# A change to a kernel

A Trainium2 kernel in Tile. Each change is traced through the code before it is run; then its result is given, and at the end why.

## The inputs

From the reference program:

~~~python
kernel_name = 'mk_xattn_ffn_d1_seqx_r4_61b588'
~~~

The reference program's inputs, by name, type and shape:

~~~text
x: float32 [4, 1024, 256]
ctx_1024: float32 [4, 77, 256]
fside_Bx16_0: float32 [4, 16]
L0_xattn_ln1_w: float32 [256]
L0_xattn_ln1_b: float32 [256]
L0_xattn_ln2_w: float32 [256]
L0_xattn_ln2_b: float32 [256]
L0_xattn_Wq: float32 [256, 1024]
L0_xattn_Wkv: float32 [256, 2048]
L0_xattn_Wout: float32 [1024, 256]
L0_ffn_Wr: float32 [256, 9]
L0_ffn_Wg: float32 [9, 256, 704]
L0_ffn_Wu: float32 [9, 256, 704]
L0_ffn_Wd: float32 [9, 704, 256]
~~~

## The kernel

This version passes the check below. Parts that the changes do not touch are left out, as marked.

~~~python
from contextlib import ExitStack, nullcontext
import concourse.bass as bass
import concourse.tile as tile
from concourse import mybir
from concourse.masks import make_identity
from concourse._compat import with_exitstack
F32 = mybir.dt.float32
F32R = mybir.dt.float32r
F16 = mybir.dt.float16
I32 = mybir.dt.int32
AF = mybir.ActivationFunctionType
ALU = mybir.AluOpType
AX = mybir.AxisListType
PSUM = bass.MemoryType.PSUM
P = 128
EPS = 1e-5
XS = 10
WS = 13
@with_exitstack
def kernel_body(
    ctx: ExitStack,
    tc: tile.TileContext,
# ... lines 23 to 37 left out
):
    nc = tc.nc
    V, S, G, T = nc.vector, nc.scalar, nc.gpsimd, nc.tensor
    B, N, D = x.shape
    J = ctx_in.shape[1]
    H = fside.shape[1]
    INNER = wq.shape[1]
    DH = INNER // H
    E, _, FF = wg.shape
    C = D // P
    NP = H // 2
    TB = 512
    NS = TB // P
    NB = B * N // TB
    BPB = N // TB
    TOK = B * N
    HJ = H * J
    NV = -(-HJ // P)
    VT = HJ - (NV - 1) * P
    NF = FF // P
    FT = FF - NF * P
    assert FT == 64 and DH == 64 and C == 2 and NB * NS * P == TOK
    ATT_SCALE = DH**-0.5
    HG = ((0, 6), (6, 12), (12, 16))
    FP = ((0, 256), (256, 512), (512, FF))
    NBLK = -(-(2 * TOK + E * (P - 1)) // P)
    ROW = D + E + 1
    x_v = x.flatten_outer_dims().rearrange("(b p s) d -> b p s d", p=P, s=NS)
    out_f = out.flatten_outer_dims()
    out_v = out_f.rearrange("(b p s) d -> b p s d", p=P, s=NS)
    kd = [[nc.dram_tensor(f"kd{b}{i}", (P, C, HJ), F32).ap() for i in range(2)] for b in range(B)]
    vd = [nc.dram_tensor(f"vd{b}", (HJ, 2 * D), F32).ap() for b in range(B)]
    cd = nc.dram_tensor("cd", (2, B, HJ), F32).ap()
    xg = nc.dram_tensor("xg", (E * TOK, ROW), F32).ap()
    const = ctx.enter_context(tc.tile_pool(name="const", bufs=1))
    wpool = ctx.enter_context(tc.tile_pool(name="wpool", bufs=1))
    stage = ExitStack()
    wst = stage.enter_context(tc.tile_pool(name="wst", bufs=2))
    ident = const.tile([P, P], F32, name="ident")
    make_identity(nc, ident)
    ident16 = const.tile([P, P], F16, name="ident16")
    V.tensor_copy(ident16, ident)
    ones16 = const.tile([P, P], F16, name="ones16")
    V.memset(ones16, 1.0)
    ones32 = const.tile([P, P], F32, name="ones32")
    V.memset(ones32, 1.0)
    tri16 = const.tile([P, P], F16, name="tri16")
# ... lines 85 to 88 left out
    onesr = const.tile([2, P], F32R, name="onesr")
    V.tensor_copy(onesr, ones32[:2])
    pcol = const.tile([P, 1], F32, name="pcol")
    G.iota(pcol, pattern=[[0, 1]], base=0, channel_multiplier=1, allow_small_or_imprecise_dtypes=True)
    tokf = const.tile([P, NB * NS], F32, name="tokf")
# ... lines 94 to 97 left out
    rank = const.tile([P, E], F32, name="rank")
    enum = const.tile([P, E], F32, name="enum")
    eoff = const.tile([P, E], F32, name="eoff")
# ... lines 101 to 104 left out
    wr_sb = const.tile([P, C, E], F32, name="wr_sb")
    lnwb = const.tile([P, 8], F32, name="lnwb")
    mcum = const.tile([P, E], F16, name="mcum")
    V.memset(mcum, 0.0)
    wmax = const.tile([P, 3 * E], F32, name="wmax")
    wmax2 = const.tile([P, 3 * E], F32, name="wmax2")
    wscl = const.tile([P, 3 * E], F32, name="wscl")
    winv = const.tile([P, 3 * E], F32, name="winv")
    wgu = wpool.tile([P, E, C, 2, 2 * FF], F16, name="wgu")
    def wgu_at(c, k, g, part):
        lo, hi = FP[k]
        n = hi - lo
        at = 4 * lo + part * 2 * n + g * n
        return c * 4 * FF + at, n
    def rsqrt(pool, v, k, name, n=P):
        t = pool.tile([P, k], F32, tag="rs_t", name=f"rst_{name}")
        r = pool.tile([P, k], F32, tag="rs_r", name=f"rsr_{name}")
        V.tensor_scalar(t[:n].bitcast(I32), v[:n].bitcast(I32), 1, None, ALU.logical_shift_right)
        V.tensor_scalar(
            r[:n].bitcast(I32), t[:n].bitcast(I32), -1.0, float(0x5F3759DF), ALU.mult, ALU.add
        )
        for _ in range(3):
            V.tensor_tensor(t[:n], r[:n], r[:n], ALU.mult)
            V.scalar_tensor_tensor(t[:n], t[:n], -0.5, v[:n], ALU.mult, ALU.mult)
            V.scalar_tensor_tensor(r[:n], t[:n], 1.5, r[:n], ALU.add, ALU.mult)
        return r
    with ExitStack() as su:
        sst = su.enter_context(tc.tile_pool(name="sst", bufs=2))
        s1 = su.enter_context(tc.tile_pool(name="s1", bufs=1))
        ps = su.enter_context(tc.tile_pool(name="ps_set", bufs=7, space=PSUM))
        def pst(name):
            return ps.tile([P, TB], F32, tag="p", name=name)
        kT = s1.tile([P, NP, B, J], F32, name="kT")
        kC = s1.tile([P, NP, B, J], F32, name="kC")
        vT = s1.tile([P, NP, B * J], F32, name="vT")
        wq_sb = s1.tile([P, C, INNER], F32, name="wq_sb")
        wqT = s1.tile([P, NP, D], F32, name="wqT")
        wo_sb = s1.tile([P, NP, D], F32, name="wo_sb")
        sc8 = s1.tile([P, NP, B], F32, name="sc8")
        cf = s1.tile([P, NP, B], F32, name="cf")
        hsel = s1.tile([P, NP, H], F32, name="hsel")
        with tc.tile_pool(name="s2", bufs=1) as s2:
            cx = s2.tile([P, B, D], F32, name="cx")
            nc.sync.dma_start(out=cx[:J], in_=ctx_in.rearrange("b j d -> j b d"))
            lnrow = s2.tile([8, P], F32, name="lnrow")
            for i, t in enumerate((ln1_w, ln1_b, ln2_w, ln2_b)):
                nc.sync.dma_start(out=lnrow[C * i : C * i + C, :], in_=t.rearrange("(c p) -> c p", p=P))
            wkv_sb = s2.tile([P, C, 2 * INNER], F32, name="wkv_sb")
            wkv_v = wkv.rearrange("(c p) f -> p c f", p=P)
            nc.sync.dma_start(out=wkv_sb[:, :, 0:INNER], in_=wkv_v[:, :, 0:INNER])
            nc.sync.dma_start(out=wq_sb, in_=wq.rearrange("(c p) f -> p c f", p=P))
            fs = s2.tile([P, B, NP, 2], F32, name="fs")
            nc.sync.dma_start(
                out=fs.rearrange("p b n t -> p (b n t)"),
                in_=fside.rearrange("b h -> (b h)").partition_broadcast(P),
            )
            nc.sync.dma_start(out=wkv_sb[:, :, INNER:], in_=wkv_v[:, :, INNER:])
            nc.sync.dma_start(out=wo_sb, in_=wout.rearrange("(n p) d -> p n d", p=P))
            nc.sync.dma_start(out=wr_sb, in_=wr.rearrange("(c p) e -> p c e", p=P))
            zrow = s2.tile([P, ROW], F32, name="zrow")
# ... lines 165 to 172 left out
            sh8 = s2.tile([P, NP, B], F32, name="sh8")
# ... lines 174 to 183 left out
            st = s2.tile([P, B, 6], F32, name="cst")
            mv = s2.tile([P, B, 2], F32, name="cmv")
# ... lines 186 to 188 left out
            ve = s2.tile([P, B], F32, name="cve")
# ... lines 190 to 196 left out
            cT = s2.tile([P, C, B * J], F32, name="cT")
# ... lines 198 to 214 left out
            qb = s2.tile([P, NP], F32, name="qb")
# ... lines 216 to 229 left out
            for n in range(NP):
                pw = pst(f"pw{n}")
                for c in range(C):
                    T.transpose(pw[:, c * P : (c + 1) * P], wq_sb[:, c, n * P : (n + 1) * P], ident)
                S.copy(wqT[:, n, :], pw[:, :D])
            for n in range(NP):
                pv = pst(f"pv{n}")
                for c in range(C):
                    T.matmul(
                        pv[:, : B * J], wkv_sb[:, c, INNER + n * P : INNER + (n + 1) * P], cT[:, c, :],
                        start=(c == 0), stop=(c == C - 1),
                    )
                S.copy(vT[:, n, :], pv[:, : B * J])
        with tc.tile_pool(name="s3", bufs=1) as s3:
            pc = pst("pc")
            for n in range(NP):
                T.matmul(
                    pc[:H, : B * J], hsel[:, n, :], kC[:, n].rearrange("p b j -> p (b j)"),
                    start=(n == 0), stop=(n == NP - 1),
                )
            chi = s3.tile([H, B * J], F32R, name="chi")
            clo = s3.tile([H, B * J], F32R, name="clo")
            S.copy(chi, pc[:H, : B * J])
            V.tensor_tensor(clo, pc[:H, : B * J], chi, ALU.subtract)
            for i, t in enumerate((chi, clo)):
                nc.sync.dma_start(
                    out=cd[i].rearrange("b (h j) -> h b j", h=H),
                    in_=t.bitcast(F32).rearrange("h (b j) -> h b j", b=B),
                )
        with tc.tile_pool(name="s3k", bufs=1) as s3:
            for c in range(C):
                khi = s3.tile([P, B, HJ], F32R, tag="khi", name=f"khi{c}")
                klo = s3.tile([P, B, HJ], F32R, tag="klo", name=f"klo{c}")
                w2 = lnwb[:, 2 * C + c : 2 * C + c + 1]
                for h in range(H):
                    rows = slice((h % 2) * DH, (h % 2) * DH + DH)
                    pk = pst(f"pkk{c}_{h}")
                    T.matmul(
                        pk[:, : B * J], wqT[rows, h // 2, c * P : (c + 1) * P],
                        kT[rows, h // 2].rearrange("p b j -> p (b j)"), start=True, stop=True,
                    )
                    pk3 = pk[:, : B * J].rearrange("p (b j) -> p b j", b=B)
                    cols = slice(h * J, (h + 1) * J)
                    S.activation(khi[:, :, cols], pk3, AF.Copy, scale=w2)
                    V.scalar_tensor_tensor(
                        klo[:, :, cols], pk3, w2, khi[:, :, cols], ALU.mult, ALU.subtract
                    )
                for b in range(B):
                    for i, t in enumerate((khi, klo)):
                        nc.sync.dma_start(out=kd[b][i][:, c, :], in_=t[:, b, :].bitcast(F32))
        with tc.tile_pool(name="s4", bufs=1) as s4:
            for g in range(-(-B * J // P)):
                r0, r1 = g * P, min((g + 1) * P, B * J)
                m = r1 - r0
                vs = s4.tile([P, H, 2 * D], F32R, tag="vs", name=f"vs{g}")
                for h in range(H):
                    rows = slice((h % 2) * DH, (h % 2) * DH + DH)
                    pv = pst(f"pvv{g}_{h}")
                    T.matmul(
                        pv[:m, :D], vT[rows, h // 2, r0:r1], wo_sb[rows, h // 2, :],
                        start=True, stop=True,
                    )
                    S.copy(vs[:m, h, :D], pv[:m, :D])
                    V.tensor_tensor(vs[:m, h, D:], pv[:m, :D], vs[:m, h, :D], ALU.subtract)
                for b in range(B):
                    a, z = max(r0, b * J), min(r1, (b + 1) * J)
                    if a < z:
                        nc.sync.dma_start(
                            out=vd[b].rearrange("(h j) d -> j h d", h=H)[a - b * J : z - b * J],
                            in_=vs[a - r0 : z - r0].bitcast(F32),
                        )
        for e in range(E):
            for g, w in enumerate((wg, wu, wd)):
                wv = w[e].rearrange("a b -> (a b)").rearrange("(p c f) -> p c f", p=P, c=C)
                for c, m in enumerate((wmax, wmax2)):
                    t = wst.tile([P, FF], F32, tag="wst", name=f"wm{e}_{g}_{c}")
                    nc.sync.dma_start(out=t, in_=wv[:, c])
                    V.tensor_reduce(
                        m[:, g * E + e : g * E + e + 1], t, AX.X, ALU.max,
                        apply_absolute_value=True,
                    )
        V.tensor_tensor(wmax, wmax, wmax2, ALU.max)
        pm = pst("pm")
        T.transpose(pm[: 3 * E, :P], wmax, ident)
        mrow = sst.tile([3 * E, 1], F32, name="mrow")
        V.tensor_reduce(mrow, pm[: 3 * E, :P], AX.X, ALU.max)
        V.tensor_scalar_max(mrow, mrow, float(2.0**-100))
        mdiag = sst.tile([3 * E, 3 * E], F32, name="mdiag")
# ... lines 318 to 328 left out
    def prepare_gate_up(e, g):
        w = (wg, wu)[g]
        scl = wscl[:, g * E + e : g * E + e + 1]
        flat = wgu[:, e].rearrange("p c h f -> p (c h f)")
        for c in range(C):
            t = wst.tile([P, FF], F32, tag="wst", name=f"wgu{e}_{g}_{c}")
            nc.sync.dma_start(out=t, in_=w[e, c * P : (c + 1) * P, :])
            for k in range(3):
                lo, hi = FP[k]
                a, n = wgu_at(c, k, g, 0)
                z, _ = wgu_at(c, k, g, 1)
                S.activation(flat[:, a : a + n], t[:, lo:hi], AF.Copy, scale=scl)
                V.scalar_tensor_tensor(
                    flat[:, z : z + n], t[:, lo:hi], scl, flat[:, a : a + n],
                    ALU.mult, ALU.subtract,
                )
    att = ExitStack()
    apool = att.enter_context(tc.tile_pool(name="apool", bufs=1))
    io = att.enter_context(tc.tile_pool(name="io", bufs=2))
    zp = att.enter_context(tc.tile_pool(name="zp", bufs=2))
    ep = att.enter_context(tc.tile_pool(name="ep", bufs=2))
    tp = att.enter_context(tc.tile_pool(name="tp", bufs=3))
    stat = att.enter_context(tc.tile_pool(name="stat", bufs=3))
    ps_s = att.enter_context(tc.tile_pool(name="ps_s", bufs=3, space=PSUM))
    ps_t = att.enter_context(tc.tile_pool(name="ps_t", bufs=2, space=PSUM))
    ps_o = att.enter_context(tc.tile_pool(name="ps_o", bufs=1, space=PSUM))
    ps_m = att.enter_context(tc.tile_pool(name="ps_m", bufs=2, space=PSUM))
    def load_batch(b):
        ks = []
        for g, (h0, h1) in enumerate(HG):
            cols = slice(h0 * J, h1 * J)
            n = (h1 - h0) * J
            t = apool.tile([P, 2, C, n], F32R, tag=f"k{g}", name=f"k{b}_{g}")
            for i in range(2):
                nc.sync.dma_start(out=t[:, i].bitcast(F32), in_=kd[b][i][:, :, cols])
            ct = apool.tile([2, n], F32R, tag=f"c{g}", name=f"c{b}_{g}")
            nc.sync.dma_start(out=ct.bitcast(F32), in_=cd[:, b, cols])
            ks.append((t, ct))
        v = apool.tile([P, NV, 2 * D], F32R, tag="v", name=f"v{b}")
        nc.sync.dma_start(
            out=v[:, : NV - 1].bitcast(F32),
            in_=vd[b][: (NV - 1) * P].rearrange("(n p) d -> p n d", p=P),
        )
        nc.sync.dma_start(out=v[:VT, NV - 1].bitcast(F32), in_=vd[b][(NV - 1) * P :])
        return ks, v
    def load_block(b):
        xt = io.tile([P, NS, D], F32, tag="x", bufs=3, name=f"x{b}")
        nc.sync.dma_start(out=xt, in_=x_v[b])
        st = stat.tile([P, NS, 6], F32, tag="bn", name=f"bn{b}")
        mv = stat.tile([P, NS, 2], F32, tag="mv", name=f"mv{b}")
        for s in range(NS):
            V.bn_stats(st[:, s, :], xt[:, s, :])
            V.bn_aggr(mv[:, s, :], st[:, s, :])
        ve = stat.tile([P, NS], F32, tag="ve", name=f"ve{b}")
        V.tensor_scalar(ve, mv[:, :, 1], 1.0 + EPS, EPS * EPS, ALU.mult, ALU.add)
        r = rsqrt(stat, ve, NS, f"a{b}")
        sc = stat.tile([P, NS, 2], F32, tag="sc", name=f"sc{b}")
        V.tensor_copy(sc[:, :, 0], r)
        V.scalar_tensor_tensor(sc[:, :, 1], mv[:, :, 0], -1.0, r, ALU.mult, ALU.mult)
        return xt, sc
    def queries(b, s, blk):
        xt, sc = blk
        nm = f"{b}_{s}"
        z = zp.tile([P, D], F32, tag="z", bufs=1, name=f"z{nm}")
        S.activation(z, xt[:, s, :], AF.Identity, bias=sc[:, s, 1:2], scale=sc[:, s, 0:1])
        pz = ps_m.tile([P, TB], F32, tag="m", name=f"pz{nm}")
        for c in range(C):
            T.transpose(pz[:, c * P : (c + 1) * P], z[:, c * P : (c + 1) * P], ident)
        zh = zp.tile([P, D], F32R, tag="zh", name=f"zh{nm}")
        zl = zp.tile([P, D], F32R, tag="zl", name=f"zl{nm}")
        S.copy(zh, pz[:, :D])
        V.tensor_tensor(zl, pz[:, :D], zh, ALU.subtract)
        return zh, zl
    def scores(b, s, zhl, ks):
        zh, zl = zhl
        nm = f"{b}_{s}"
        ex = ep.tile([P, HJ], F32, tag="ex", name=f"ex{nm}")
        mx = stat.tile([P, H], F32, tag="mx", name=f"mx{nm}")
        sm = stat.tile([P, H], F32, tag="sm", name=f"sm{nm}")
        rs = stat.tile([P, H], F32, tag="rs", name=f"rs{nm}")
        for g, (h0, h1) in enumerate(HG):
            n = (h1 - h0) * J
            kt, ct = ks[g]
            pg = ps_s.tile([P, TB], F32, tag="s", name=f"ps{nm}_{g}")
            T.matmul(pg[:, :n], onesr, ct, start=True, stop=False)
            for c in range(C):
                cc = slice(c * P, (c + 1) * P)
                T.matmul(pg[:, :n], zh[:, cc], kt[:, 0, c, :], start=False, stop=False)
                T.matmul(pg[:, :n], zh[:, cc], kt[:, 1, c, :], start=False, stop=False)
                T.matmul(pg[:, :n], zl[:, cc], kt[:, 0, c, :], start=False, stop=(c == C - 1))
            V.tensor_reduce(
                mx[:, h0:h1], pg[:, :n].rearrange("p (h j) -> p h j", j=J), AX.X, ALU.max,
                negate=True,
            )
            for h in range(h0, h1):
                S.activation(
                    ex[:, h * J : (h + 1) * J], pg[:, (h - h0) * J : (h - h0 + 1) * J], AF.Exp,
                    bias=mx[:, h : h + 1], accum_out=sm[:, h : h + 1],
                )
            V.reciprocal(rs[:, h0:h1], sm[:, h0:h1])
            ex3 = ex[:, h0 * J : h1 * J].rearrange("p (h j) -> p h j", j=J)
            G.tensor_tensor(
                ex3, ex3, rs[:, h0:h1].unsqueeze(2).to_broadcast([P, h1 - h0, J]), ALU.mult
            )
        return ex
    def values(b, s, ex, v, blk):
        xt, _ = blk
        nm = f"{b}_{s}"
        po = ps_o.tile([P, 2 * D], F32, tag="o", name=f"po{nm}")
        halves = []
        for q in range(0, NV, 4):
            k = min(4, NV - q)
            ah = tp.tile([P, 4, P], F32R, tag="ah", name=f"ah{nm}_{q}")
            al = tp.tile([P, 4, P], F32R, tag="al", name=f"al{nm}_{q}")
            pt = ps_t.tile([P, 4, P], F32, tag="t", name=f"pt{nm}_{q}")
            for i in range(k):
                j = q + i
                m = P if j < NV - 1 else VT
                T.transpose(pt[:m, i, :], ex[:, j * P : j * P + m], ident)
            parts = [(P, slice(0, k))]
            if q + k == NV and VT < P:
                parts = [(P, slice(0, k - 1)), (VT, slice(k - 1, k))]
            for m, a in parts:
                S.copy(ah[:m, a], pt[:m, a])
                V.tensor_tensor(al[:m, a], pt[:m, a], ah[:m, a], ALU.subtract)
            halves.append((ah, al))
        for j in range(NV):
            m = P if j < NV - 1 else VT
            ah, al = halves[j // 4]
            T.matmul(po, ah[:m, j % 4], v[:m, j, :], start=(j == 0), stop=False)
            T.matmul(po[:, :D], al[:m, j % 4], v[:m, j, :D], start=False, stop=(j == NV - 1))
        t = zp.tile([P, D], F32, tag="pb", name=f"pb{nm}")
        S.copy(t, po[:, D:])
        G.tensor_tensor(t, t, xt[:, s, :], ALU.add)
        V.tensor_tensor(xt[:, s, :], po[:, :D], t, ALU.add)
    def first(p, k, name):
        V.tensor_tensor(p, p, rank.unsqueeze(1).to_broadcast([P, k, E]), ALU.mult)
        top = stat.tile([P, k], F32, tag="top", name=f"top{name}")
        V.tensor_reduce(top, p, AX.X, ALU.max)
        V.tensor_tensor(p, p, top.unsqueeze(2).to_broadcast([P, k, E]), ALU.is_equal)
    def dispatch(b, s0, k, x1):
        nm = f"{b}_{s0}"
        wide = [P, k, E]
        def small(name, shape=(P, k), dt=F32):
            return stat.tile(list(shape), dt, tag=f"r_{name}", bufs=2, name=f"r_{name}{nm}")
        def over(t):
            return t.unsqueeze(2).to_broadcast(wide)
        st, mv, ve = small("st", (P, k, 6)), small("mv2", (P, k, 2)), small("ve2")
        for i in range(k):
            V.bn_stats(st[:, i, :], x1[:, s0 + i, :])
            V.bn_aggr(mv[:, i, :], st[:, i, :])
        V.tensor_scalar_add(ve, mv[:, :, 1], EPS)
        r = rsqrt(stat, ve, k, f"f{nm}")
        sc, bi = small("sc2"), small("bi2")
        V.tensor_scalar_mul(sc, r, float(2**XS))
        V.scalar_tensor_tensor(bi, mv[:, :, 0], -1.0, sc, ALU.mult, ALU.mult)
        pr = ps_m.tile([P, TB], F32, tag="m", name=f"pr{nm}")
        rows = []
        for i in range(k):
            s = s0 + i
            xs = zp.tile([P, D], F32, tag="xs", name=f"xs{nm}_{i}")
            S.activation(xs, x1[:, s, :], AF.Identity, bias=bi[:, i : i + 1], scale=sc[:, i : i + 1])
            row = tp.tile([P, ROW], F32, tag="row", bufs=4, name=f"row{nm}_{i}")
            r16 = row[:, :D].bitcast(F16)
            S.copy(r16[:, :D], xs)
            G.tensor_tensor(r16[:, D:], xs, r16[:, :D], ALU.subtract)
            V.tensor_copy(row[:, ROW - 1 :], tokf[:, b * NS + s : b * NS + s + 1])
            rows.append(row)
            px = ps_m.tile([P, TB], F32, tag="m", name=f"px{nm}_{i}")
            for c in range(C):
                T.transpose(px[:, c * P : (c + 1) * P], xs[:, c * P : (c + 1) * P], ident)
            xT = zp.tile([P, D], F32, tag="xT", name=f"xT{nm}_{i}")
            S.copy(xT, px[:, :D])
            for c in range(C):
                T.matmul(
                    pr[:, i * E : (i + 1) * E], xT[:, c * P : (c + 1) * P], wr_sb[:, c, :],
                    start=(c == 0), stop=(c == C - 1),
                )
        lg = pr[:, : k * E].rearrange("p (s e) -> p s e", s=k)
        mx, pb = small("mx"), small("pb", wide)
        V.tensor_reduce(mx, lg, AX.X, ALU.max)
        V.tensor_tensor(pb, lg, over(mx), ALU.subtract)
        S.activation(pb, pb, AF.Exp, scale=float(2.0**-XS))
        sm, rs = small("sm"), small("rs")
        V.tensor_reduce(sm, pb, AX.X, ALU.add)
        V.reciprocal(rs, sm)
        V.tensor_tensor(pb, pb, over(rs), ALU.mult)
        m1, o1 = small("m1"), small("o1", wide)
        V.tensor_reduce(m1, pb, AX.X, ALU.max)
        V.tensor_tensor(o1, pb, over(m1), ALU.is_equal)
        first(o1, k, f"{nm}a")
        rest = small("rest", wide)
        V.scalar_tensor_tensor(rest, o1, -2.0, pb, ALU.mult, ALU.add)
# ... lines 522 to 531 left out
        pp = ps_m.tile([P, TB], F32, tag="m", name=f"pp{nm}")
# ... lines 533 to 540 left out
        at, ati = small("at", (P, 2, k)), small("ati", (P, 2, k), I32)
# ... lines 542 to 546 left out
        if b == 0 and s0 == 0:
# ... lines 548 to 550 left out
            pq = ps_m.tile([P, TB], F32, tag="m", name="pcand")
            T.transpose(pq[:E, :P], cand, ident)
            cmax = small("cmax", (E, 1))
            V.tensor_reduce(cmax, pq[:E, :P], AX.X, ALU.max)
            crow = small("crow", (E, P))
            V.tensor_copy(crow, cmax.to_broadcast([E, P]))
            nc.sync.dma_start(
                out=xg.rearrange("(e r) w -> e r w", r=TOK)[:, 0:P, ROW - 1 :].rearrange("e r w -> e (r w)"),
                in_=crow,
            )
        both, rb = small("both"), small("rb")
        V.tensor_tensor(o1, o1, o2, ALU.add)
        V.tensor_tensor(o1, o1, pb, ALU.mult)
        V.tensor_tensor(both, m1, m2, ALU.add)
        V.reciprocal(rb, both)
        for i in range(k):
            V.tensor_scalar_mul(rows[i][:, D : D + E], o1[:, i, :], rb[:, i : i + 1])
            for c in range(2):
                G.indirect_dma_start(
                    out=xg, out_offset=bass.IndirectOffsetOnAxis(ap=ati[:, c, i : i + 1], axis=0),
                    in_=rows[i], in_offset=None, bounds_check=E * TOK - 1, oob_is_err=True,
                )
    batch = load_batch(0)
    blk = load_block(0)
    zhl = queries(0, 0, blk)
    late = None
    todo = []
    subs = [(b, s) for b in range(NB) for s in range(NS)]
    x1s = {}
    prep = [(e, g) for e in range(E) for g in range(2)]
    for i, (b, s) in enumerate(subs):
        x1s[b] = blk[0]
        ex = scores(b, s, zhl, batch[0])
        cur = (b, s, ex, batch[1], blk)
        if i + 1 < len(subs):
            b2, s2 = subs[i + 1]
            if s2 == 0:
                if b2 % BPB == 0:
                    pass
                blk = load_block(b2)
            zhl = queries(b2, s2, blk)
        if late is not None:
            values(*late)
            lb, ls = late[0], late[1]
            if ls == NS - 1:
                nc.sync.dma_start(out=out_v[lb], in_=x1s[lb])
                if lb < NB - 1:
                    dispatch(lb, 0, NS, x1s[lb])
            if lb == NB - 1 and ls == 1:
                dispatch(lb, 0, 2, x1s[lb])
            if lb == NB - 1 and ls == 2:
                dispatch(lb, 2, 1, x1s[lb])
        if i + 1 < len(subs) and subs[i + 1][1] == 0 and subs[i + 1][0] % BPB == 0:
            batch = load_batch(subs[i + 1][0] // BPB)
        if i % 2 == 1 or i == len(subs) - 1:
            n = 2 if i == len(subs) - 3 else 1
            for _ in range(n):
                if prep:
                    prepare_gate_up(*prep.pop(0))
        late = cur
    values(*late)
    nc.sync.dma_start(out=out_v[NB - 1], in_=x1s[NB - 1])
    dispatch(NB - 1, NS - 1, 1, x1s[NB - 1])
    while prep:
        prepare_gate_up(*prep.pop(0))
    att.close()
    stage.close()
    epool = ctx.enter_context(tc.tile_pool(name="epool", bufs=1))
    wsd = ctx.enter_context(tc.tile_pool(name="wsd", bufs=2))
    xp = ctx.enter_context(tc.tile_pool(name="xp", bufs=3))
    hp = ctx.enter_context(tc.tile_pool(name="hp", bufs=2))
    htp = ctx.enter_context(tc.tile_pool(name="htp", bufs=3))
    yp = ctx.enter_context(tc.tile_pool(name="yp", bufs=3))
    ps_g = ctx.enter_context(tc.tile_pool(name="ps_g", bufs=4, space=PSUM))
    ps_h = ctx.enter_context(tc.tile_pool(name="ps_h", bufs=2, space=PSUM))
    ps_x = ctx.enter_context(tc.tile_pool(name="ps_x", bufs=1, space=PSUM))
    ps_d = ctx.enter_context(tc.tile_pool(name="ps_d", bufs=1, space=PSUM))
    plan = ExitStack()
    pp_ = plan.enter_context(tc.tile_pool(name="plan", bufs=1))
    def ptile(name, shape, dt=F32):
        return pp_.tile(list(shape), dt, name=name)
    NQ = 6
    pn = ps_x.tile([P, TB], F32, tag="x", name="pn")
# ... lines 634 to 653 left out
    q = ptile("q", (P, NQ))
    def pick(dst, table, name):
        t = ptile(f"pk_{name}", (P, E))
        V.tensor_tensor(t, own, table, ALU.mult)
        V.tensor_reduce(dst, t, AX.X, ALU.add)
# ... lines 659 to 677 left out
    pq = ps_d.tile([P, TB], F32, tag="d", name="pq")
    T.matmul(pq[:, : NQ * NBLK], ones32, qd.rearrange("p a b -> p (a b)"), start=True, stop=True)
    tab = epool.tile([P, NQ, NBLK], F32, name="tab")
    V.tensor_copy(tab, pq[:, : NQ * NBLK].rearrange("p (a b) -> p a b", a=NQ))
    tabi = epool.tile([P, 2, NBLK], I32, name="tabi")
# ... lines 683 to 685 left out
    own_w = epool.tile([P, NBLK, E], F32, name="own_w")
# ... lines 687 to 696 left out
    wdt = epool.tile([P, E, NF + 1, 2 * D], F16, name="wdt")
    G.memset(wdt[64:P, :, NF, D:], 0.0)
    for e in range(E):
        t = wsd.tile([P, NF + 1, D], F32, tag="wst", name=f"wd{e}")
# ... lines 701 to 712 left out
    last_load, last_mm = [None], [None]
    def behind(ins):
        return nullcontext() if ins is None else tc.issue_after(getattr(ins, "ins", ins))
    def fetch(b):
        with behind(last_load[0]):
            first_row = nc.sync.value_load(tabi[0:1, 1, b : b + 1], min_val=0, max_val=E * TOK - P)
        row = xp.tile([P, ROW], F32, tag="row", name=f"row{b}")
        last_load[0] = nc.sync.dma_start(out=row, in_=xg[bass.ds(first_row, P), :])
        idx = xp.tile([P, 1], I32, tag="idx", bufs=6, name=f"idx{b}")
        V.tensor_copy(idx, row[:, ROW - 1 :])
        cwt = xp.tile([P, E], F32, tag="cwt", name=f"cwt{b}")
        wt = xp.tile([P, 1], F32, tag="wt", bufs=6, name=f"wt{b}")
        V.tensor_tensor(cwt, row[:, D : D + E], own_w[:, b, :], ALU.mult)
        V.tensor_reduce(wt, cwt, AX.X, ALU.add)
        px = ps_x.tile([P, 2 * C, P], F16, tag="x", name=f"px{b}")
# ... lines 728 to 730 left out
        xT = xp.tile([P, 2 * C, P], F16, tag="xT", name=f"xT{b}")
# ... lines 732 to 735 left out
    def gate_up(b, fx, h, k):
        xT, ev, _, _ = fx
        lo, hi = FP[k]
        n = hi - lo
        pg = ps_g.tile([P, TB], F32, tag="g", name=f"pg{b}_{k}")
# ... lines 741 to 749 left out
        sl = hp.tile([P, 256], F32, tag="sl", name=f"sl{b}_{k}")
# ... lines 751 to 756 left out
    def turn(b, h):
        hh = htp.tile([P, NF + 1, P], F16, tag="hh", name=f"hh{b}")
        hl = htp.tile([P, NF, P], F16, tag="hl", name=f"hl{b}")
        for q0, k in ((0, 4), (4, 2)):
            pt = ps_h.tile([P, 4, P], F32, tag="h", name=f"ph{b}_{q0}")
            for i in range(k):
                T.transpose(pt[:, i, :], h[:, (q0 + i) * P : (q0 + i + 1) * P], ident)
            S.copy(hh[:, q0 : q0 + k], pt[:, :k])
            w = min(k, NF - q0)
            V.tensor_tensor(hl[:, q0 : q0 + w], pt[:, :w], hh[:, q0 : q0 + w], ALU.subtract)
            if w < k:
                V.tensor_tensor(hh[FT:, NF], pt[FT:, k - 1], hh[FT:, NF], ALU.subtract)
        return hh, hl
    def down(b, fx, hhl):
        _, ev, idx, wt = fx
        hh, hl = hhl
        pd = ps_d.tile([P, 2 * D], F32, tag="d", name=f"pd{b}")
        for f in range(NF):
            T.matmul(pd, hh[:, f], wdt[:, bass.ds(ev, 1), f, :], start=(f == 0), stop=False)
            T.matmul(pd[:, :D], hl[:, f], wdt[:, bass.ds(ev, 1), f, :D], start=False, stop=False)
        T.matmul(pd, hh[:, NF], wdt[:, bass.ds(ev, 1), NF, :], start=False, stop=True)
        t = yp.tile([P, D], F32, tag="t", name=f"t{b}")
        y = yp.tile([P, D], F32, tag="y", name=f"y{b}")
        S.activation(t, pd[:, D:], AF.Copy, scale=wt)
        V.scalar_tensor_tensor(y, pd[:, :D], wt, t, ALU.mult, ALU.add)
        G.indirect_dma_start(
            out=out_f, out_offset=bass.IndirectOffsetOnAxis(ap=idx, axis=0), in_=y, in_offset=None,
            bounds_check=TOK - 1, oob_is_err=True, compute_op=ALU.add,
        )
    nxt = fetch(0)
    old = None
    for b in range(NBLK):
        fx = nxt
        h = hp.tile([P, (NF + 1) * P], F32, tag="h", name=f"h{b}")
# ... lines 791 to 802 left out
_INS = [
# ... lines 804 to 808 left out
_OUTS = [((4, 1024, 256), "float32")]
def kernel(**inputs):
# ... lines 811 to 817 left out
    for name in _INS:
        a = _np.ascontiguousarray(inputs[name])
        arrays[f"in_{name}_dram"] = a
        args.append(nc.dram_tensor(f"in_{name}_dram", a.shape, _mybir.dt.from_np(a.dtype), kind="ExternalInput").ap())
    for i, (shape, dtype) in enumerate(_OUTS):
        dt = _mybir.dt.from_np(_np.dtype(dtype))
        args.append(nc.dram_tensor(f"out_{i}_dram", shape, dt, kind="ExternalOutput").ap())
# ... lines 825 to 830 left out
~~~

## The check

Each version is built for the chip and then run in the instruction-level simulator with its race detector on. The run must end, and the outputs must be finite and agree with the reference within bounds. A version can fail by a data race, a semaphore race, a deadlock, NaN or inf, wrong values, a read of memory that it has not written, or a refusal by the build. The simulator fills memory that was never written with NaN and refuses most reads of bytes that still belong to an earlier tile. Tile gives a tile its slot at its first write; tiles of one tag take their slots in the order in which the code first writes them, while other ready work may be reordered; a deadlock over slots is found when the kernel is built. The race detector takes semaphore waits and drains, with what follows from them, as order. Queue order serves between TensorE's matmuls and transposes, except in the row-tile case below; on another engine it does not order a compute instruction's write after an earlier compute instruction's read, whatever the distance. It also counts as data races, when nothing orders them, two engines on one PSUM bank and 32-partition quadrant, reads included; two matmuls from different row tiles of one tiling mode into one bank and quadrant; and two Pool instructions in which different Q7 cores both read or both write the same 16 partitions, the cores being counted from each operand's start partition. A wait on an engine's compute instruction covers its earlier compute instructions. Most reads of SBUF or PSUM bytes last written under another tensor's name are refused, padding included.

## Change 1, to the kernel above

~~~diff
--- before.py
+++ after.py
@@ -65,8 +65,8 @@
     x_v = x.flatten_outer_dims().rearrange("(b p s) d -> b p s d", p=P, s=NS)
     out_f = out.flatten_outer_dims()
     out_v = out_f.rearrange("(b p s) d -> b p s d", p=P, s=NS)
-    kd = [[nc.dram_tensor(f"kd{b}{i}", (P, C, HJ), F32).ap() for i in range(2)] for b in range(B)]
-    vd = [nc.dram_tensor(f"vd{b}", (HJ, 2 * D), F32).ap() for b in range(B)]
+    kd = [nc.dram_tensor(f"kd{b}", (P, C, HJ), F32).ap() for b in range(B)]
+    vd = [nc.dram_tensor(f"vd{b}", (HJ, D), F32).ap() for b in range(B)]
     cd = nc.dram_tensor("cd", (2, B, HJ), F32).ap()
     xg = nc.dram_tensor("xg", (E * TOK, ROW), F32).ap()
     const = ctx.enter_context(tc.tile_pool(name="const", bufs=1))
@@ -135,9 +135,7 @@
         def pst(name):
             return ps.tile([P, TB], F32, tag="p", name=name)
         kT = s1.tile([P, NP, B, J], F32, name="kT")
-        kC = s1.tile([P, NP, B, J], F32, name="kC")
         vT = s1.tile([P, NP, B * J], F32, name="vT")
-        wq_sb = s1.tile([P, C, INNER], F32, name="wq_sb")
         wqT = s1.tile([P, NP, D], F32, name="wqT")
         wo_sb = s1.tile([P, NP, D], F32, name="wo_sb")
         sc8 = s1.tile([P, NP, B], F32, name="sc8")
@@ -145,6 +143,8 @@
         hsel = s1.tile([P, NP, H], F32, name="hsel")
         with tc.tile_pool(name="s2", bufs=1) as s2:
             cx = s2.tile([P, B, D], F32, name="cx")
+            kC = s2.tile([P, NP, B, J], F32, name="kC")
+            wq_sb = s2.tile([P, C, INNER], F32, name="wq_sb")
             nc.sync.dma_start(out=cx[:J], in_=ctx_in.rearrange("b j d -> j b d"))
             lnrow = s2.tile([8, P], F32, name="lnrow")
             for i, t in enumerate((ln1_w, ln1_b, ln2_w, ln2_b)):
@@ -240,15 +240,14 @@
                         start=(c == 0), stop=(c == C - 1),
                     )
                 S.copy(vT[:, n, :], pv[:, : B * J])
-        with tc.tile_pool(name="s3", bufs=1) as s3:
             pc = pst("pc")
             for n in range(NP):
                 T.matmul(
                     pc[:H, : B * J], hsel[:, n, :], kC[:, n].rearrange("p b j -> p (b j)"),
                     start=(n == 0), stop=(n == NP - 1),
                 )
-            chi = s3.tile([H, B * J], F32R, name="chi")
-            clo = s3.tile([H, B * J], F32R, name="clo")
+            chi = s2.tile([H, B * J], F32R, name="chi")
+            clo = s2.tile([H, B * J], F32R, name="clo")
             S.copy(chi, pc[:H, : B * J])
             V.tensor_tensor(clo, pc[:H, : B * J], chi, ALU.subtract)
             for i, t in enumerate((chi, clo)):
@@ -256,10 +255,9 @@
                     out=cd[i].rearrange("b (h j) -> h b j", h=H),
                     in_=t.bitcast(F32).rearrange("h (b j) -> h b j", b=B),
                 )
-        with tc.tile_pool(name="s3k", bufs=1) as s3:
+        with tc.tile_pool(name="s3", bufs=1) as s3:
             for c in range(C):
-                khi = s3.tile([P, B, HJ], F32R, tag="khi", name=f"khi{c}")
-                klo = s3.tile([P, B, HJ], F32R, tag="klo", name=f"klo{c}")
+                ks = s3.tile([P, B, HJ], F32, tag="ks", bufs=2, name=f"ks{c}")
                 w2 = lnwb[:, 2 * C + c : 2 * C + c + 1]
                 for h in range(H):
                     rows = slice((h % 2) * DH, (h % 2) * DH + DH)
@@ -270,18 +268,17 @@
                     )
                     pk3 = pk[:, : B * J].rearrange("p (b j) -> p b j", b=B)
                     cols = slice(h * J, (h + 1) * J)
-                    S.activation(khi[:, :, cols], pk3, AF.Copy, scale=w2)
-                    V.scalar_tensor_tensor(
-                        klo[:, :, cols], pk3, w2, khi[:, :, cols], ALU.mult, ALU.subtract
-                    )
+                    if h % 2:
+                        V.tensor_scalar_mul(ks[:, :, cols], pk3, w2)
+                    else:
+                        S.activation(ks[:, :, cols], pk3, AF.Copy, scale=w2)
                 for b in range(B):
-                    for i, t in enumerate((khi, klo)):
-                        nc.sync.dma_start(out=kd[b][i][:, c, :], in_=t[:, b, :].bitcast(F32))
-        with tc.tile_pool(name="s4", bufs=1) as s4:
+                    nc.sync.dma_start(out=kd[b][:, c, :], in_=ks[:, b, :])
+        with tc.tile_pool(name="s4", bufs=2) as s4:
             for g in range(-(-B * J // P)):
                 r0, r1 = g * P, min((g + 1) * P, B * J)
                 m = r1 - r0
-                vs = s4.tile([P, H, 2 * D], F32R, tag="vs", name=f"vs{g}")
+                vs = s4.tile([P, H, D], F32, tag="vs", name=f"vs{g}")
                 for h in range(H):
                     rows = slice((h % 2) * DH, (h % 2) * DH + DH)
                     pv = pst(f"pvv{g}_{h}")
@@ -289,14 +286,16 @@
                         pv[:m, :D], vT[rows, h // 2, r0:r1], wo_sb[rows, h // 2, :],
                         start=True, stop=True,
                     )
-                    S.copy(vs[:m, h, :D], pv[:m, :D])
-                    V.tensor_tensor(vs[:m, h, D:], pv[:m, :D], vs[:m, h, :D], ALU.subtract)
+                    if h % 2:
+                        V.tensor_copy(vs[:m, h, :], pv[:m, :D])
+                    else:
+                        S.copy(vs[:m, h, :], pv[:m, :D])
                 for b in range(B):
                     a, z = max(r0, b * J), min(r1, (b + 1) * J)
                     if a < z:
                         nc.sync.dma_start(
                             out=vd[b].rearrange("(h j) d -> j h d", h=H)[a - b * J : z - b * J],
-                            in_=vs[a - r0 : z - r0].bitcast(F32),
+                            in_=vs[a - r0 : z - r0],
                         )
         for e in range(E):
             for g, w in enumerate((wg, wu, wd)):
@@ -353,24 +352,33 @@
     ps_t = att.enter_context(tc.tile_pool(name="ps_t", bufs=2, space=PSUM))
     ps_o = att.enter_context(tc.tile_pool(name="ps_o", bufs=1, space=PSUM))
     ps_m = att.enter_context(tc.tile_pool(name="ps_m", bufs=2, space=PSUM))
-    def load_batch(b):
+    def load_keys(b):
         ks = []
         for g, (h0, h1) in enumerate(HG):
             cols = slice(h0 * J, h1 * J)
             n = (h1 - h0) * J
-            t = apool.tile([P, 2, C, n], F32R, tag=f"k{g}", name=f"k{b}_{g}")
-            for i in range(2):
-                nc.sync.dma_start(out=t[:, i].bitcast(F32), in_=kd[b][i][:, :, cols])
+            kh = apool.tile([P, C, n], F32R, tag=f"kh{g}", name=f"kh{b}_{g}")
+            kl = apool.tile([P, C, n], F32R, tag=f"kl{g}", name=f"kl{b}_{g}")
+            nc.sync.dma_start(out=kl.bitcast(F32), in_=kd[b][:, :, cols])
+            S.copy(kh, kl.bitcast(F32))
+            V.tensor_tensor(kl, kl.bitcast(F32), kh, ALU.subtract)
             ct = apool.tile([2, n], F32R, tag=f"c{g}", name=f"c{b}_{g}")
             nc.sync.dma_start(out=ct.bitcast(F32), in_=cd[:, b, cols])
-            ks.append((t, ct))
-        v = apool.tile([P, NV, 2 * D], F32R, tag="v", name=f"v{b}")
+            ks.append((kh, kl, ct))
+        return ks
+    def load_values(b):
+        vh = apool.tile([P, NV, D], F32R, tag="vh", name=f"vh{b}")
+        vl = apool.tile([P, NV, D], F32R, tag="vl", name=f"vl{b}")
         nc.sync.dma_start(
-            out=v[:, : NV - 1].bitcast(F32),
+            out=vl[:, : NV - 1].bitcast(F32),
             in_=vd[b][: (NV - 1) * P].rearrange("(n p) d -> p n d", p=P),
         )
-        nc.sync.dma_start(out=v[:VT, NV - 1].bitcast(F32), in_=vd[b][(NV - 1) * P :])
-        return ks, v
+        nc.sync.dma_start(out=vl[:VT, NV - 1].bitcast(F32), in_=vd[b][(NV - 1) * P :])
+        for m, a, z in ((P, 0, 5), (P, 5, NV - 1), (VT, NV - 1, NV)):
+            raw = vl[:m, a:z].bitcast(F32)
+            S.copy(vh[:m, a:z], raw)
+            G.tensor_tensor(vl[:m, a:z], raw, vh[:m, a:z], ALU.subtract)
+        return vh, vl
     def load_block(b):
         xt = io.tile([P, NS, D], F32, tag="x", bufs=3, name=f"x{b}")
         nc.sync.dma_start(out=xt, in_=x_v[b])
@@ -408,14 +416,14 @@
         rs = stat.tile([P, H], F32, tag="rs", name=f"rs{nm}")
         for g, (h0, h1) in enumerate(HG):
             n = (h1 - h0) * J
-            kt, ct = ks[g]
+            kh, kl, ct = ks[g]
             pg = ps_s.tile([P, TB], F32, tag="s", name=f"ps{nm}_{g}")
             T.matmul(pg[:, :n], onesr, ct, start=True, stop=False)
             for c in range(C):
                 cc = slice(c * P, (c + 1) * P)
-                T.matmul(pg[:, :n], zh[:, cc], kt[:, 0, c, :], start=False, stop=False)
-                T.matmul(pg[:, :n], zh[:, cc], kt[:, 1, c, :], start=False, stop=False)
-                T.matmul(pg[:, :n], zl[:, cc], kt[:, 0, c, :], start=False, stop=(c == C - 1))
+                T.matmul(pg[:, :n], zh[:, cc], kh[:, c, :], start=False, stop=False)
+                T.matmul(pg[:, :n], zh[:, cc], kl[:, c, :], start=False, stop=False)
+                T.matmul(pg[:, :n], zl[:, cc], kh[:, c, :], start=False, stop=(c == C - 1))
             V.tensor_reduce(
                 mx[:, h0:h1], pg[:, :n].rearrange("p (h j) -> p h j", j=J), AX.X, ALU.max,
                 negate=True,
@@ -434,7 +442,8 @@
     def values(b, s, ex, v, blk):
         xt, _ = blk
         nm = f"{b}_{s}"
-        po = ps_o.tile([P, 2 * D], F32, tag="o", name=f"po{nm}")
+        vh, vl = v
+        po = ps_o.tile([P, D], F32, tag="o", name=f"po{nm}")
         halves = []
         for q in range(0, NV, 4):
             k = min(4, NV - q)
@@ -455,12 +464,10 @@
         for j in range(NV):
             m = P if j < NV - 1 else VT
             ah, al = halves[j // 4]
-            T.matmul(po, ah[:m, j % 4], v[:m, j, :], start=(j == 0), stop=False)
-            T.matmul(po[:, :D], al[:m, j % 4], v[:m, j, :D], start=False, stop=(j == NV - 1))
-        t = zp.tile([P, D], F32, tag="pb", name=f"pb{nm}")
-        S.copy(t, po[:, D:])
-        G.tensor_tensor(t, t, xt[:, s, :], ALU.add)
-        V.tensor_tensor(xt[:, s, :], po[:, :D], t, ALU.add)
+            T.matmul(po, ah[:m, j % 4], vh[:m, j, :], start=(j == 0), stop=False)
+            T.matmul(po, ah[:m, j % 4], vl[:m, j, :], start=False, stop=False)
+            T.matmul(po, al[:m, j % 4], vh[:m, j, :], start=False, stop=(j == NV - 1))
+        V.tensor_tensor(xt[:, s, :], po, xt[:, s, :], ALU.add)
     def first(p, k, name):
         V.tensor_tensor(p, p, rank.unsqueeze(1).to_broadcast([P, k, E]), ALU.mult)
         top = stat.tile([P, k], F32, tag="top", name=f"top{name}")
@@ -482,13 +489,16 @@
         sc, bi = small("sc2"), small("bi2")
         V.tensor_scalar_mul(sc, r, float(2**XS))
         V.scalar_tensor_tensor(bi, mv[:, :, 0], -1.0, sc, ALU.mult, ALU.mult)
-        pr = ps_m.tile([P, TB], F32, tag="m", name=f"pr{nm}")
+        yield
         rows = []
+        lgs = small("lgs", wide)
         for i in range(k):
+            if i == 2:
+                yield
             s = s0 + i
             xs = zp.tile([P, D], F32, tag="xs", name=f"xs{nm}_{i}")
             S.activation(xs, x1[:, s, :], AF.Identity, bias=bi[:, i : i + 1], scale=sc[:, i : i + 1])
-            row = tp.tile([P, ROW], F32, tag="row", bufs=4, name=f"row{nm}_{i}")
+            row = tp.tile([P, ROW], F32, tag="row", bufs=6, name=f"row{nm}_{i}")
             r16 = row[:, :D].bitcast(F16)
             S.copy(r16[:, :D], xs)
             G.tensor_tensor(r16[:, D:], xs, r16[:, :D], ALU.subtract)
@@ -501,10 +511,12 @@
             S.copy(xT, px[:, :D])
             for c in range(C):
                 T.matmul(
-                    pr[:, i * E : (i + 1) * E], xT[:, c * P : (c + 1) * P], wr_sb[:, c, :],
+                    px[:, D : D + E], xT[:, c * P : (c + 1) * P], wr_sb[:, c, :],
                     start=(c == 0), stop=(c == C - 1),
                 )
-        lg = pr[:, : k * E].rearrange("p (s e) -> p s e", s=k)
+            V.tensor_copy(lgs[:, i, :], px[:, D : D + E])
+        yield
+        lg = lgs
         mx, pb = small("mx"), small("pb", wide)
         V.tensor_reduce(mx, lg, AX.X, ALU.max)
         V.tensor_tensor(pb, lg, over(mx), ALU.subtract)
@@ -564,53 +576,62 @@
         V.tensor_tensor(both, m1, m2, ALU.add)
         V.reciprocal(rb, both)
         for i in range(k):
+            if i:
+                yield
             V.tensor_scalar_mul(rows[i][:, D : D + E], o1[:, i, :], rb[:, i : i + 1])
             for c in range(2):
                 G.indirect_dma_start(
                     out=xg, out_offset=bass.IndirectOffsetOnAxis(ap=ati[:, c, i : i + 1], axis=0),
                     in_=rows[i], in_offset=None, bounds_check=E * TOK - 1, oob_is_err=True,
                 )
-    batch = load_batch(0)
+    keys, vals = load_keys(0), load_values(0)
     blk = load_block(0)
     zhl = queries(0, 0, blk)
     late = None
-    todo = []
     subs = [(b, s) for b in range(NB) for s in range(NS)]
-    x1s = {}
     prep = [(e, g) for e in range(E) for g in range(2)]
+    steps = []
+    def advance():
+        if steps and next(steps[0], steps) is steps:
+            steps.pop(0)
+    def finish(late):
+        values(*late)
+        b, s, _, _, (x1, _) = late
+        if s == NS - 1:
+            nc.sync.dma_start(out=out_v[b], in_=x1)
+        if b < NB - 1:
+            if s == NS - 1:
+                steps.append(dispatch(b, 0, NS, x1))
+        elif s:
+            a, k = ((0, 2), (2, 1), (3, 1))[s - 1]
+            steps.append(dispatch(b, a, k, x1))
     for i, (b, s) in enumerate(subs):
-        x1s[b] = blk[0]
-        ex = scores(b, s, zhl, batch[0])
-        cur = (b, s, ex, batch[1], blk)
+        fresh = s == 0 and b % BPB == 0 and i > 0
+        if fresh:
+            finish(late)
+            late = None
+            vals = load_values(b // BPB)
+        ex = scores(b, s, zhl, keys)
+        cur = (b, s, ex, vals, blk)
         if i + 1 < len(subs):
             b2, s2 = subs[i + 1]
             if s2 == 0:
+                blk = load_block(b2)
                 if b2 % BPB == 0:
-                    pass
-                blk = load_block(b2)
+                    keys = load_keys(b2 // BPB)
             zhl = queries(b2, s2, blk)
         if late is not None:
-            values(*late)
-            lb, ls = late[0], late[1]
-            if ls == NS - 1:
-                nc.sync.dma_start(out=out_v[lb], in_=x1s[lb])
-                if lb < NB - 1:
-                    dispatch(lb, 0, NS, x1s[lb])
-            if lb == NB - 1 and ls == 1:
-                dispatch(lb, 0, 2, x1s[lb])
-            if lb == NB - 1 and ls == 2:
-                dispatch(lb, 2, 1, x1s[lb])
-        if i + 1 < len(subs) and subs[i + 1][1] == 0 and subs[i + 1][0] % BPB == 0:
-            batch = load_batch(subs[i + 1][0] // BPB)
-        if i % 2 == 1 or i == len(subs) - 1:
-            n = 2 if i == len(subs) - 3 else 1
-            for _ in range(n):
-                if prep:
-                    prepare_gate_up(*prep.pop(0))
+            finish(late)
+        advance()
+        if b == NB - 1:
+            advance()
+            advance()
+        if i >= 6 and prep and (i % 3 or i % 2):
+            prepare_gate_up(*prep.pop(0))
         late = cur
-    values(*late)
-    nc.sync.dma_start(out=out_v[NB - 1], in_=x1s[NB - 1])
-    dispatch(NB - 1, NS - 1, 1, x1s[NB - 1])
+    finish(late)
+    while steps:
+        advance()
     while prep:
         prepare_gate_up(*prep.pop(0))
     att.close()
@@ -770,15 +791,17 @@
     def down(b, fx, hhl):
         _, ev, idx, wt = fx
         hh, hl = hhl
-        pd = ps_d.tile([P, 2 * D], F32, tag="d", name=f"pd{b}")
+        pd = ps_d.tile([P, D], F32, tag="d", name=f"pd{b}")
         for f in range(NF):
-            T.matmul(pd, hh[:, f], wdt[:, bass.ds(ev, 1), f, :], start=(f == 0), stop=False)
-            T.matmul(pd[:, :D], hl[:, f], wdt[:, bass.ds(ev, 1), f, :D], start=False, stop=False)
-        T.matmul(pd, hh[:, NF], wdt[:, bass.ds(ev, 1), NF, :], start=False, stop=True)
-        t = yp.tile([P, D], F32, tag="t", name=f"t{b}")
+            w = wdt[:, bass.ds(ev, 1), f, :]
+            T.matmul(pd, hh[:, f], w[:, :, :D], start=(f == 0), stop=False)
+            T.matmul(pd, hh[:, f], w[:, :, D:], start=False, stop=False)
+            T.matmul(pd, hl[:, f], w[:, :, :D], start=False, stop=False)
+        w = wdt[:, bass.ds(ev, 1), NF, :]
+        T.matmul(pd, hh[:, NF], w[:, :, :D], start=False, stop=False)
+        T.matmul(pd, hh[:, NF], w[:, :, D:], start=False, stop=True)
         y = yp.tile([P, D], F32, tag="y", name=f"y{b}")
-        S.activation(t, pd[:, D:], AF.Copy, scale=wt)
-        V.scalar_tensor_tensor(y, pd[:, :D], wt, t, ALU.mult, ALU.add)
+        S.activation(y, pd, AF.Copy, scale=wt)
         G.indirect_dma_start(
             out=out_f, out_offset=bass.IndirectOffsetOnAxis(ap=idx, axis=0), in_=y, in_offset=None,
             bounds_check=TOK - 1, oob_is_err=True, compute_op=ALU.add,
~~~

### Trace

1. Diff in order.
   - `kd`/`vd`: one F32 DRAM tensor per batch instead of hi and lo parts.
   - `kC`, `wq_sb`, `chi`, `clo` move into `s2`. Pool `s3` holds `ks` (bufs=2), and `s4` holds F32 `vs` (bufs=2).
   - Evacuations of `pk`/`pv` alternate between VectorE and ScalarE.
   - `load_batch` splits into `load_keys` (tags kh/kl/c) and `load_values` (tags vh/vl), with the hi/lo split done on chip.
   - `scores` and `values` read the new tiles. `po` is 256 columns, and tag `pb` goes.
   - `dispatch` becomes a generator. `pr` is replaced by columns D:D+E of `px` plus `lgs`, and `row` gets bufs=6.
   - The main loop gains `steps`, `advance`, `finish` and `fresh`, and prep timing changes.
   - `down`: three matmuls per f into a 256-column `pd`, with one ScalarE evacuation.

2. Shapes. The output (4, 1024, 256) gives B=4, N=1024, D=256, TOK=4096. With TB=512, NS=4, NB=8, BPB=2, so `subs` has 32 entries and i = 4b+s. `HG` gives H=16, and `turn` handles six chunks, so NF=5 and FF=704.

3. Are the moved setup tiles still alive at their readers? The `pc` matmuls read `kC`, and the lines are now inside the `s2` block at the same indentation as the `pv` loop. The printed reads of `wq_sb` are the `pw` transposes, also in `s2`. `khi`+`klo` become two `ks` buffers of the same size, and two half-width `vs` equal one old `vs`. Space does not grow there beyond `chi` and `clo`, which take the place of pool `s3`. This closes.

4. `V.tensor_scalar_mul(ks[:, :, cols], pk3, w2)` has a PSUM input, an SBUF output and a [P,1] scalar, which is legal for VectorE. Each `pk` is read by a single engine. Each head writes its own columns, and the DMA reads all 16 heads after both engines. This closes.

5. `load_keys`: the DMA writes `kl` through a bitcast, `S.copy(kh, ...)` reads it, and `V.tensor_tensor(kl, kl..., kh)` overwrites it at identical addresses. The owner name is unchanged and Tile orders the three. For `load_values`, the row ranges (P,0:5), (P,5:NV-1), (VT,NV-1:NV) cover exactly what the two DMAs wrote. The GpSimd subtract touches SBUF only, and all its operands start at partition 0. `values` reads `vh[:m, j]` and `vl[:m, j]` with the same m. No unwritten byte is read.

6. Can the single-buffered batch tiles lock up? At i=7, `load_keys(1)` is emitted after `scores(1,3,...)`, the last reader of the batch-0 keys. At i=8 `fresh` holds: `finish(late)` emits the last reader of the batch-0 values, and only then `load_values(1)` writes. The same order holds at i=15/16 and i=23/24. These are safe.

7. `px`: the transposes fill columns 0:256, `S.copy(xT, px[:, :D])` reads them, and the matmul into `px[:, D : D + E]` needs `xT`, so it follows the copy. Its `start` clears only written-bits for the bank, as the PSUM page of the Trainium skill states. The transposed data is not accumulated again, so the router sums stand.

8. How many advances does one full `dispatch` need? With k=4 the stops are: after `bi` (1), `if i == 2: yield` (2), after the row loop (3), and `if i: yield` at i=1, 2, 3 (4, 5, 6). The seventh call ends the generator and pops it. A block lasts only four subs and the loop makes one `advance()` per sub until b=7, so a backlog grows.

9. Timeline by hand.
   - dispatch(0) is appended at i=4, when `finish` handles sub 3, and takes i=4..10.
   - dispatch(1) is appended at i=8 and starts at i=11, because only `steps[0]` moves. It takes i=11..17.
   - dispatch(2) is appended at i=12 and starts at i=18: first part at i=18, rows 0 and 1 at i=19, rows 2 and 3 at i=20.
   - dispatch(3) starts at i=25.

10. Does the backlog outlive the x tiles? `xt = io.tile(..., tag="x", bufs=3)`, and `load_block(b2)` runs at i=4*b2-1. x_3 at i=11 needs x_0, last read by dispatch(0)'s third part at i=6: fine. x_4 at i=15 needs x_1, last read at i=13: fine. x_5 at i=19 needs a slot while x_2, x_3 and x_4 are held. x_4 is the block being processed, x_3 waits for dispatch(3), and x_2 is still needed by dispatch(2)'s rows at i=19 and i=20. In iteration 19 `blk = load_block(b2)` and `zhl = queries(b2, s2, blk)` both stand before `advance()`, so x_5's first write comes in the code before four remaining reads of x_2.

11. Can those reads simply be scheduled ahead of the blocked load? They are `S.activation(xs, x1[:, s, :], ...)`. Tag `xs` is in `zp`, bufs=2. Rows 0 and 1 can take the two slots once the earlier rows release them. Row 2 needs row 0's slot, which frees only after `T.transpose(px[...], xs[...], ident)` for row 0. That `px` has tag "m" in `ps_m`, shared with `pz` of `queries(5, 0)`, which is emitted earlier in iteration 19. Tiles of one tag get their first writes in code order, so row 0's `px` waits for `pz`. `pz` is transposed from `z`, and `z` is an activation of x_5.

12. The cycle, in full: x_5's load waits for x_2's release. x_2's release waits for rows 2 and 3 of dispatch(2). Row 2 waits for an `xs` slot held until row 0's transposes into `px`. `px` waits behind `pz` of block 5. `pz` waits for x_5. Reordering other ready work cannot break it, since each link is data or slot order. Taking x_3's slot instead does not help, as its reader dispatch(3) starts only at i=25, after dispatch(2) in the same tags.

13. Does the triple advance rescue it? `if b == NB - 1:` adds advances only from i=28, past i=19. The previous version emitted the whole `dispatch(lb, 0, NS, ...)` in one iteration, so its reads of x came before the load that reuses the slot.

14. Remaining places. In `row`, six buffers serve four rows per dispatch, and dispatches run one after another. dispatch(1)'s fourth row reuses a slot whose indirect DMAs were emitted earlier. Prep has enough turns from i=6 on, and the final `while prep` drains any rest. `down`: `w[:, :, :D]` and `w[:, :, D:]` are slices of the three-dimensional operand, and all matmuls accumulate in one bank under one start. `S.activation(y, pd, AF.Copy, scale=wt)` is a per-partition scale from PSUM. No fault there.

15. Weighing: no value, memory or legality fault was found. The slot cycle at i=19 does not depend on timing and is found when the build allocates slots, before any simulation. The forecast is a deadlock over the `x`, `xs` and `m` slots.

Verdict before the run: it deadlocks (chance of passing: 4 in 100).

### Result

The version deadlocked.

~~~text
DeadlockException: Deadlock detected!
Tile x5_3929 (needed by I-3930, InstDMACopy from kernel.py::384) is waiting for a slot of tag 'x' of pool 'io' (bufs=3); all of that tag's slots are held by x2_1871, x3_2574, x4_3285.
Tile c3_0_4669 (needed by I-4670, InstDMACopy from kernel.py::366) is waiting for a slot of tag 'c0' of pool 'apool' (bufs=1); all of that tag's slots are held by c2_0_3320.
Tile c3_1_4676 (needed by I-4677, InstDMACopy from kernel.py::366) is waiting for a slot of tag 'c1' of pool 'apool' (bufs=1); all of that tag's slots are held by c2_1_3327.
Tile c3_2_4683 (needed by I-4684, InstDMACopy from kernel.py::366) is waiting for a slot of tag 'c2' of pool 'apool' (bufs=1); all of that tag's slots are held by c2_2_3334.
Tile xs2_0_2_4194 (needed by I-4195, InstActivation from kernel.py::500) is waiting for a slot of tag 'xs' of pool 'zp' (bufs=2); all of that tag's slots are held by xs2_0_0_4028, xs2_0_1_4042.
Tile kl3_0_4665 (needed by I-4666, InstDMACopy from kernel.py::362) is waiting for a slot of tag 'kl0' of pool 'apool' (bufs=1); all of that tag's slots are held by kl2_0_3316.
Tile kl3_1_4672 (needed by I-4673, InstDMACopy from kernel.py::362) is waiting for a slot of tag 'kl1' of pool 'apool' (bufs=1); all of that tag's slots are held by kl2_1_3323.
Tile kl3_2_4679 (needed by I-4680, InstDMACopy from kernel.py::362) is waiting for a slot of tag 'kl2' of pool 'apool' (bufs=1); all of that tag's slots are held by kl2_2_3330.
Tile vl3_4837 (needed by I-4838, InstDMACopy from kernel.py::372) is waiting for a slot of tag 'vl' of pool 'apool' (bufs=1); all of that tag's slots are held by vl2_3488.
Tile ps5_1_0_4242 (needed by I-4243, InstMatmult from kernel.py::421) is waiting for a slot of tag 's' of pool 'ps_s' (bufs=3); all of that tag's slots are held by ps5_0_0_4076, ps5_0_1_4093, ps5_0_2_4110.
If the tiles on a line above must be live at the same time, raise bufs= for their tag or give some of them another tag.
[cut]
~~~

## Trying a fix

Steps 8 to 12 found it: `x5_3929` waits while `x2_1871` is held; `xs2_0_2_4194` waits behind `xs2_0_0_4028` and `xs2_0_1_4042`. Seven calls per dispatch against four iterations need a faster steady rate: more `x` buffers would only absorb a growing backlog.

~~~diff
--- before.py
+++ after.py
@@ -624,6 +624,6 @@
             finish(late)
         advance()
+        advance()
         if b == NB - 1:
-            advance()
             advance()
         if i >= 6 and prep and (i % 3 or i % 2):
~~~

Two calls per iteration give eight per block for seven needed. dispatch(b) starts at i = 4b+4, reads its last x row at 4b+5 and ends at 4b+7, while x_(b+3) loads at 4b+11. The last block keeps three calls. No buffer or space is added, and every printed reuse then follows its old reader in the code. The remaining risk is a build, space or race fault of the on-chip splitting that the deadlock hid; passing is likely. Chance of passing: 82 in 100.

The patched version passed the check.

The run confirms that two calls per iteration remove the deadlock and that no second fault lay behind it in the check; the patched version was not run on a chip. It cures the fault and keeps the generator. It gives up some of the spread: two parts of a dispatch now share an iteration. For dispatch(6) the forecast's "reads its last x row at 4b+5 and ends at 4b+7" is false: with three calls these fall at i=28 and i=30.

## Why change 1 failed

The rule comes from the message and the statement of the check: a tile waits until a holder of its tag's slot is released, and tiles of one tag are first written in code order. A reuse is therefore safe where every read of the old tile stands before the new tile's first write, if the same holds for every tag. Where no other slot of the tag can come free, a read that stands after that write is safe only if it can run first, without waiting for anything that needs the new tile. Before the change, one iteration emitted the whole `dispatch`, so its reads of x always stood there.

On a chip. The build stops while the instructions are being ordered, so no program exists and nothing reaches a chip.

The trace in hindsight. The forecast was right, and by the real cause. Steps 8 to 12 decided it, and their numbers hold when recounted. The result confirms the `x` and `xs` links by name; the `m` link of step 11 rests on the code. The waits on `c`, `kl` and `vl` do not contradict step 6: those loads come after their readers, which are likely stalled with block 5. Step 8 assumes that the left-out lines of `dispatch` hold no further `yield`. Step 14 says that prep has enough turns without counting them, but the final `while prep` would cover any rest. The patched version changed only the rate of calls and passed, which bears out the backlog as the cause.

To carry over. When a routine is split into a generator that a loop advances, count its calls against the rate at which new generators are queued, and check that the last queued read of each buffered tile is emitted before the load that reuses its slot, or can run without anything that waits for that load, well past the first few blocks.
